# A change to a kernel

A Trainium2 kernel in raw Bass. Each change is traced through the code before it is run; then its result is given, and at the end why.

## The inputs

From the reference program:

~~~python
kernel_name = 'mk_adaln_d4_jaxref_r8_b0dc43'
~~~

The reference program's inputs, by name, type and shape:

~~~text
L0_attn_x: float32 [16, 256, 128]
L0_attn_w_qkv: float32 [128, 384]
L0_attn_w_out: float32 [128, 128]
L0_attn_bandha_gate: float32 [16, 8]
L0_ffn_gate_w: float32 [64, 128]
L0_ffn_gate_bias: float32 [64]
L0_ffn_w_gate: float32 [64, 128, 64]
L0_ffn_w_up: float32 [64, 128, 64]
L0_ffn_w_down: float32 [64, 64, 128]
L0_c: float32 [16, 128]
L0_wmod: float32 [128, 768]
L1_attn_Wq: float32 [128, 256]
L1_attn_Wk: float32 [128, 256]
L1_attn_Wv: float32 [128, 256]
L1_attn_Wo: float32 [256, 128]
L1_attn_lambda_q1: float32 [16, 8]
L1_attn_lambda_k1: float32 [16, 8]
L1_attn_lambda_q2: float32 [16, 8]
L1_attn_lambda_k2: float32 [16, 8]
L1_attn_rms_scale: float32 [16]
L1_ffn_Wfc_s: float32 [128, 512]
L1_ffn_bfc_s: float32 [512]
L1_ffn_Wproj_s: float32 [512, 128]
L1_ffn_bproj_s: float32 [128]
L1_ffn_Wr: float32 [128, 8]
L1_ffn_Wfc: float32 [8, 128, 512]
L1_ffn_bfc: float32 [8, 512]
L1_ffn_Wproj: float32 [8, 512, 128]
L1_ffn_bproj: float32 [8, 128]
L1_c: float32 [16, 128]
L1_wmod: float32 [128, 768]
L2_attn_Wq: float32 [128, 128]
L2_attn_bq: float32 [128]
L2_attn_Wk: float32 [8, 128]
L2_attn_Wv: float32 [8, 128]
L2_attn_bv: float32 [8]
L2_attn_Wo: float32 [128, 128]
L2_attn_bo: float32 [128]
L2_ffn_g1: float32 [128]
L2_ffn_g2: float32 [128]
L2_ffn_wq: float32 [128, 128]
L2_ffn_wk: float32 [128, 32]
L2_ffn_wv: float32 [128, 32]
L2_ffn_wo: float32 [128, 128]
L2_ffn_gate: float32 [128, 4]
L2_ffn_w1: float32 [4, 128, 384]
L2_ffn_w2: float32 [4, 384, 128]
L2_ffn_w3: float32 [4, 128, 384]
L2_c: float32 [16, 128]
L2_wmod: float32 [128, 768]
L3_attn_ln1_w: float32 [128]
L3_attn_ln1_b: float32 [128]
L3_attn_wq: float32 [128, 128]
L3_attn_bq: float32 [128]
L3_attn_wk: float32 [128, 128]
L3_attn_bk: float32 [128]
L3_attn_wv: float32 [128, 128]
L3_attn_bv: float32 [128]
L3_attn_wo: float32 [128, 128]
L3_attn_bo: float32 [128]
L3_attn_ln2_w: float32 [128]
L3_attn_ln2_b: float32 [128]
L3_attn_fc_w: float32 [128, 512]
L3_attn_fc_b: float32 [512]
L3_attn_proj_w: float32 [512, 128]
L3_attn_proj_b: float32 [128]
L3_ffn_w_router: float32 [8, 128]
L3_ffn_w1: float32 [8, 128, 176]
L3_ffn_w2: float32 [8, 176, 128]
L3_ffn_w3: float32 [8, 128, 176]
L3_c: float32 [16, 128]
L3_wmod: float32 [128, 768]
~~~

## The kernel

This version passes the check below. Parts that the changes do not touch are left out, as marked.

~~~python
from contextlib import ExitStack
import numpy as np
import concourse.bass as bass
from concourse import mybir
P = 128
F32 = mybir.dt.float32
BF16 = mybir.dt.bfloat16
ALU = mybir.AluOpType
ACT = mybir.ActivationFunctionType
AX = mybir.AxisListType.X
NB, T, D = 16, 256, 128
NTOK = NB * T
HD = 8
# ... lines 14 to 30 stand in the diff
    cos, sin = np.cos(ang), np.sin(ang)
    for r in range(P):
        d = r // 16 % HD
# ... lines 34 to 39 stand in the diff
        self.sems, self.free = {}, []
# ... lines 41 to 48 stand in the diff
        self.counts = {k: 0 for k in ("in", "act", "step", "run", "pos", "val", "t", "hi", "res", "mid", "lo", "z", "tm")}
        self.bank = [ctx.enter_context(nc.psum_tensor(f"bank{i}", [P, 512], F32)) for i in range(8)]
        self.ID = self.CST[:, C_ID:C_ID + P]
        self.MEAN = self.CST[:, C_MEAN:C_MEAN + P]
    def sb(self, name, shape, dt=F32, ctx=None):
        return (ctx or self.ctx).enter_context(self.nc.sbuf_tensor(name, shape, dt))
    def sem(self, name):
        if name not in self.sems:
            self.sems[name] = self.ctx.enter_context(self.nc.semaphore(name))
        return self.sems[name]
def start_phase(c, x_in):
# ... lines 60 to 62 left out
    with ExitStack() as ctx:
# ... lines 64 to 66 left out
        SG = c.sb("SGm", [P, 4, 2, NB], ctx=ctx)
# ... lines 68 to 70 left out
        const_ready, silu_ready, mod_mm, mod_copied, mod_done, sign_done = (
            c.sem(n) for n in ("const_ready", "silu_ready", "mod_mm", "mod_copied", "mod_done", "sign_done"))
# ... lines 73 to 92 left out
        def _(pe):
# ... lines 94 to 102 left out
            for l in range(4):
                for j in range(6):
                    m = pe.matmul(b[2][:, (l * 6 + j) * NB:(l * 6 + j + 1) * NB],
                                  WM[:, l, j * D:(j + 1) * D], SC[:, l, :], start=True, stop=True)
            m.then_inc(mod_mm, 1)
# ... lines 108 to 117 stand in the diff
            v.wait_ge(mod_mm, 1)
            v.tensor_copy(c.MOD[:, :, :, :].rearrange("p l j b -> p (l j b)"), b[2][:, 0:24 * NB]).then_inc(mod_copied, 1)
# ... lines 120 to 162 left out
        self.sem, self.base, self.per = sem, 0, 1
    def value(self, b, k=None):
        return b * self.per + (self.base + (self.per if k is None else k))
def after(eng, signal, b, k=None):
    value = signal.value(b, k)
    if not isinstance(value, int) or value > 0:
        eng.wait_ge(signal.sem, value)
# ... lines 170 to 180 left out
def attention_phase(c, cfg):
    nc, bank = c.nc, c.bank
    NH, HK, HV, VW = cfg["NH"], cfg["HK"], cfg["HV"], cfg["VW"]
    causal, rope, diff = cfg["causal"], cfg.get("rope"), cfg.get("diff")
    centered, eps = cfg["centered"], cfg["eps"]
    R = NH // 16
    KR = HD * min(HK, 16)
# ... lines 188 to 198 stand in the diff
    SRC, DST = cfg["src"], cfg["dst"]
    with ExitStack() as ctx:
# ... lines 201 to 208 stand in the diff
        RES = sb("RES", [P, 2, T])
# ... lines 210 to 230 stand in the diff
            CX2 = sb("CX2", [P, 2, 4, VW])
            LQ = sb("LQ", [P, 4, 16, HD])
# ... lines 233 to 254 stand in the diff
        f_ready = rope_ready if rope else qk_copied
        loads = [(WQ[:, :], cfg["wq"]), (WK[:, :], cfg["wk"]), (WV[:, :], cfg["wv"]),
# ... lines 257 to 259 left out
        if cfg.get("bv"):
            loads.append((BV[:, :], cfg["bv"]))
        if cfg.get("gate"):
            loads += [(HM[:, :], "headmask"), (OH[:, :], "phases"), (SG[:, :], cfg["gate"])]
# ... lines 264 to 269 stand in the diff
        def steps(eng, step):
            for t in range(-2, 2):
# ... lines 272 to 280 left out
        N_SCORES = cfg["score_slots"]
        heads_at = lambda h: range(*(min(max(k - L_SCORES, 0), N_SCORES) * NH // N_SCORES for k in (h, h + 1)))
# ... lines 283 to 293 stand in the diff
        def _(sp):
            for dst, src in loads:
# ... lines 296 to 314 stand in the diff
                            after(sp, ready, b, r + 1)
                            for n, pair in enumerate(PAIRS):
                                rows = slice(HD * n, HD * n + HD)
                                if pair[0] == a:
                                    sp.dma_start(QH[rows, j, 16 * r:16 * r + 16, :], SPL[:, r, a, 0, :]).then_inc(parts_sent[r].sem, 16)
                                if pair[1] == a:
                                    sp.dma_start(KH[rows, j, 16 * r:16 * r + min(HK, 16), :], SPL[0:KR, r, a, 1, :]).then_inc(parts_sent[r].sem, 16)
# ... lines 322 to 334 stand in the diff
                        b = t + 2
                        if h == L_POW:
# ... lines 337 to 344 left out
                        for r in range(R):
                            if h == L_SPLIT[r]:
                                after(pool, hi_ready, b, r + 1)
                                after(pool, lo_ready, b, r)
                                nc.gpsimd.tensor_tensor(RES[:, :, :], QKF[:, :, :], SPL[:, r, 0, :, :], ALU.subtract)\
                                    .then_inc(res_ready.sem, 1)
# ... lines 351 to 371 stand in the diff
            if diff:
# ... lines 373 to 379 stand in the diff
                for h in range(NH):
                    if has(2, t):
# ... lines 382 to 388 left out
                        if h == L_XN:
                            after(act, xn_ready, b)
                            after(act, v_ready, b - 1)
                            scale, shift = (c.MOD[:, l, 1, one(b)], c.MOD[:, l, 0, one(b)]) if centered else (COL[:, 3:4], 0.0)
                            nc.scalar.activation(H[:, :], XN[:, :], ACT.Identity, bias=shift, scale=scale).then_inc(h_ready.sem, 1)
                        if h == L_V + 1 and not cfg.get("bv"):
                            after(act, v_ready, b)
# ... lines 396 to 403 stand in the diff
                                after(act, parts_sent[r], b - 1)
                                nc.scalar.copy(SPL[:, r, 0, :, :], QKF[:, :, :]).then_inc(hi_ready.sem, 1)
                            if h == L_SPLIT[r] + 1:
                                after(act, res_ready, b, r + 1)
                                nc.scalar.copy(SPL[:, r, 1, :, :], RES[:, :, :]).then_inc(mid_ready.sem, 1)
# ... lines 409 to 422 stand in the diff
                            after(act, dif_ready, b)
                            nc.scalar.activation(CSQ[:, :, :, :], CX[:, (m - 1) % 3, :, :, :], ACT.Square).then_inc(csq_ready.sem, 1)
                        if h == L_CTT:
                            after(act, ctt_ready, b)
                            after(act, o_ready, b - 1)
                            nc.scalar.activation(CTT[:, :, :].rearrange("p r t -> p (r t)"), bank[7][:, 0:R2 * T], ACT.Identity,
# ... lines 429 to 441 stand in the diff
            pe.wait_ge(w_in, NW)
            if cfg.get("gate"):
                pe.wait_ge(sgm_ready, 1)
                pe.matmul(bank[6][:, 0:T], SGM[:, :], OH[:, :], start=True, stop=True).then_inc(gate_mm, 1)
                pe.wait_ge(gate_ready, 1)
            def scores(b, j, h):
# ... lines 448 to 499 stand in the diff
                        if h == L_MEAN and centered:
                            after(pe, v_copied, b - 1)
                            pe.matmul(bank[6][:, 0:T], c.MEAN, SRC[:, tok(b)], start=True, stop=True).then_inc(mean_ready.sem, 1)
                        if h == L_VAR:
                            after(pe, v_copied, b - 1)
                            after(pe, sq_ready, b)
                            for n in range(2):
                                mm = pe.matmul(bank[6][:, T + n:T + n + 1], SQ[:, n * P:(n + 1) * P], c.MEAN[:, 0:1],
                                               start=True, stop=True)
                            mm.then_inc(var_ready.sem, 1)
                        if h == L_BC:
                            after(pe, dg_ready, b)
                            for n in range(2):
                                mm = pe.matmul(bank[6][:, T + n * P:T + (n + 1) * P], c.ONES[:, :], DG[:, n, :], start=True, stop=True)
                            mm.then_inc(bc_ready.sem, 1)
                        for n in range(QK):
                            if h == L_QK + 2 * n * U:
                                after(pe, h_ready, b)
                                after(pe, qk_copied, b, n)
                                if rope:
                                    w = (WQ, WK)[n]
                                    pe.matmul(bank[6][:, 0:T], w[:, 0:P], H[:, :], start=True, stop=True)
                                    mm = pe.matmul(bank[6][:, T:2 * T], w[:, P:2 * P], H[:, :], start=True, stop=True)
                                else:
                                    pe.matmul(bank[6][:, 0:T], WQ[:, n * P:(n + 1) * P], H[:, :], start=True, stop=True)
                                    mm = pe.matmul(bank[6][0:KR, T:2 * T], WK[:, n * P:n * P + KR], H[:, :], start=True, stop=True)
                                mm.then_inc(qk_ready.sem, 1)
# ... lines 527 to 533 stand in the diff
                        for n in heads_at(h):
# ... lines 535 to 549 stand in the diff
                                if has(0, t):
                                    after(pe, cx_ready, t, 1)
                            else:
                                after(pe, cx_ready, b)
                            for n in range(2):
                                for r in range(R2):
                                    src = CX[:, (m - 1) % 3, n, :, :].rearrange("p h d -> p (h d)")[:, r * P:(r + 1) * P]
                                    mm = pe.transpose(bank[7][:, r * T + n * P:r * T + (n + 1) * P], src, c.ID)
                            mm.then_inc(ctt_ready.sem, 1)
                        if h == L_OUT:
                            after(pe, ctt_copied, b)
# ... lines 561 to 598 stand in the diff
                v.tensor_scalar(SGM[:, :], HM[:, :], SG[:, 0:1], None, ALU.mult).then_inc(sgm_ready, 1)
                v.wait_ge(gate_mm, 1)
                v.tensor_copy(GATE[:, :], bank[6][:, 0:T]).then_inc(gate_ready, 1)
            if diff:
# ... lines 603 to 605 left out
                v.wait_ge(le_ready, 1)
                v.scalar_tensor_tensor(NLAM[:, :], LE[:, 1, :], -0.8, LE[:, 0, :], ALU.add, ALU.subtract).then_inc(lam_ready, 1)
                v.tensor_scalar(COL[:, 2:3], COL[:, 2:3], 1.0 - 0.8, None, ALU.mult).then_inc(lam_ready, 1)
# ... lines 609 to 623 stand in the diff
                after(v, dif_ready, b, 2 * s + 1)
                v.tensor_tensor(CX2[:, :, :, :], o[:, :, :, 0:VW], scale, ALU.mult).then_inc(cx_ready.sem, 1)
                after(v, cx_ready, b, s + 1)
                v.tensor_tensor(CX[:, j, :, 2 * s:2 * s + 2, :], CX2[:, :, 0:4:2, :], CX2[:, :, 1:4:2, :], ALU.add).then_inc(dif_ready.sem, 1)
# ... lines 628 to 637 left out
            def step(t, m):
                for h in range(NH):
                    if has(2, t):
# ... lines 641 to 681 left out
                        if h == L_V + 1 and cfg.get("bv"):
                            after(v, v_ready, b)
# ... lines 684 to 693 stand in the diff
                            maxima(b, n)
                        if h == L_NMQ and causal:
# ... lines 696 to 705 stand in the diff
                            v.tensor_reduce(CM[:, :, :], CSQ[:, :, :, :], AX, ALU.add).then_inc(cm_ready.sem, 1)
                            after(v, cm_ready, b, 1)
                            v.tensor_scalar(CM[:, :, :], CM[:, :, :], 1.0 / VW, 1e-5, ALU.mult, ALU.add).then_inc(cm_ready.sem, 1)
# ... lines 709 to 713 left out
                        if h == L_TMP:
                            after(v, o_ready, b)
                            after(v, x_updated, b - 1)
                            if cfg.get("plain"):
                                v.tensor_copy(TMP[:, :], bank[7][:, 0:T]).then_inc(tmp_ready.sem, 1)
                            else:
                                v.tensor_scalar(TMP[:, :], bank[7][:, 0:T], COL[:, 1:2], c.MOD[:, l, 2, one(b)],
# ... lines 721 to 732 stand in the diff
    return slice(b * n, (b + 1) * n) if isinstance(b, int) else bass.ds(b * n, n)
def one(b):
    return slice(b, b + 1) if isinstance(b, int) else bass.ds(b, 1)
def norm_phase(c, cfg, NT, LG=None, prefetch=()):
    nc, bank, SRC, centered = c.nc, c.bank, cfg["nsrc"], cfg["ncentered"]
    E = cfg.get("E", 0) if LG is not None else 0
    with ExitStack() as ctx:
        sb = lambda name, shape, dt=F32: c.sb(cfg["name"] + "n" + name, shape, dt, ctx)
        XC, SQ, XN = sb("XC", [P, 4, T]), sb("SQ", [P, 2, T]), sb("XN", [P, T])
        H = sb("H", [P, 4, T])
        VE, RS, DG = sb("VE", [P, 2, 2]), sb("RS", [P, 2, 2]), sb("DG", [P, 2, 2, P])
        COL, WR = sb("COL", [P, 2]), sb("WR", [P, max(E, 1)])
        S = signals(c, n_mean=int(centered), n_xc=int(centered), n_sq=1, n_var=1, n_ve=1, n_rs=1, n_dg=1, n_bc=1, n_xn=1,
                    n_h=1, n_copied=1, n_logits=int(E > 0), n_lg=int(E > 0))
        mean, xc, sq, var, ve, rs, dg, bc, xn, hr, copied, logits, lg = S
        w_in = c.sem(cfg["name"] + "n_w_in")
        loads = ([(COL[:, 0:1], cfg["ngain"])] if cfg.get("ngain") else []) \
            + ([(COL[:, 1:2], cfg["nshift"])] if cfg.get("nshift") else []) + ([(WR[:, :], cfg["wr"])] if E else [])
        has = lambda stage, t: not isinstance(t, int) or 0 <= t + stage < NB
# ... lines 752 to 864 left out
def combine_phase(c, cfg, LG, CB3, CBF):
    nc, bank, E, name = c.nc, c.bank, cfg["E"], cfg["name"]
    N = NT_TILES
    G = 8
    with ExitStack() as ctx:
        sb = lambda nm, shape, dt=F32: c.sb(name + "c" + nm, shape, dt, ctx)
        PB, W = sb("PB", [P, N, E]), sb("W", [P, N, E])
# ... lines 872 to 875 left out
        EP = min(E, 32)
# ... lines 877 to 879 left out
        if E == 64:
# ... lines 881 to 883 left out
            RUN = sb("RUN", [P, N, E])
# ... lines 885 to 1035 left out
    nc, bank, name = c.nc, c.bank, cfg["name"]
# ... lines 1037 to 1049 left out
        sb = lambda nm, shape, dt=F32: c.sb(name + "e" + nm, shape, dt, ctx)
# ... lines 1051 to 1182 left out
def linear_attention_phase(c, NT):
    nc, bank = c.nc, c.bank
    N = NT_TILES
    with ExitStack() as ctx:
        sb = lambda nm, shape, dt=F32: c.sb("l" + nm, shape, dt, ctx)
        WQKV, BIAS, WO, BO = sb("WQKV", [P, 384]), sb("BIAS", [1, 384]), sb("WO", [P, P]), sb("BO", [P, 1])
        X, V, RL, EX, FQK = sb("X", [P, 2, P]), sb("V", [P, 2, P]), sb("RL", [P, 256]), sb("EX", [P, 256]), sb("F", [P, 2, 256])
        M1, M2 = sb("M1", [P, 2, 8, 8, 16]), sb("M2", [P, 16, 8, 8])
        KV, KS, NUM, DQ = sb("KV", [P, 8, 8]), sb("KS", [P, 8]), sb("NUM", [P, 16, 8]), sb("DQ", [P, 16, 8])
        DN, RD, AT, ATT = sb("DN", [P, 16]), sb("RD", [P, 16]), sb("AT", [P, 2, P]), sb("ATT", [P, P])
        w_in = c.sem("l_w_in")
        S = signals(c, l_x=1, l_p=1, l_v=1, l_rl=1, l_ex=1, l_f=1, l_m1=1, l_kv=1, l_ks=1, l_m2=1, l_num=1,
                    l_dq=1, l_dn=2, l_rd=1, l_at=1, l_t=1, l_att=1, l_o=1, l_y=1)
        xr, pr, vr, rl, ex, fr, m1, kv, ks, m2, num, dq, dn, rd, at, tr, att, orr, yr = S
        has = lambda stage, t: not isinstance(t, int) or 0 <= t + stage < N
# ... lines 1198 to 1308 left out
def ffn(c, cfg):
    with ExitStack() as ctx:
        sb = lambda nm, shape, dt=F32: c.sb(cfg["name"] + nm, shape, dt, ctx)
        NCH, E = cfg["NCH"], cfg.get("E")
# ... lines 1313 to 1315 left out
        w_in = c.sem(cfg["name"] + "w_in")
# ... lines 1317 to 1320 left out
        CBF = sb("CBF", [8, NTOK]) if cfg.get("ebias") else None
# ... lines 1322 to 1328 left out
def build(nc, ins, out):
    with ExitStack() as ctx:
# ... lines 1331 to 1349 left out
        attention_phase(c, dict(name="a4", score_slots=8, layer=2, centered=False, eps=rms["neps"], NH=16, HK=16, HV=4, VW=8, CW=128,
                                causal=True, rope=True, plain=True, gain="g1", wq="wq4", wk="wk4", wv="wv4", wo="wo4",
                                src=c.HT, dst=c.HT))
# ... lines 1353 to 1365 left out
def layout(x):
    f = lambda a: np.ascontiguousarray(np.asarray(a))
    heads = lambda w, n: f(w.reshape(-1, n // 16, 16, HD).transpose(0, 1, 3, 2).reshape(w.shape[0], -1))
    col = lambda a: f(np.asarray(a).reshape(-1, 1))
    i = {"consts": constants(), "x": f(x["L0_attn_x"]), "zero": np.zeros((P, 1), np.float32)}
    for l in range(4):
# ... lines 1372 to 1378 stand in the diff
        cycle = (5, 6, 7, 8)[h % 4]
# ... lines 1380 to 1383 left out
    i["wq1"], i["wk1"], i["wv1"] = heads(x["L1_attn_Wq"], 32), heads(x["L1_attn_Wk"], 32), f(x["L1_attn_Wv"])
    i["wo1"] = f(x["L1_attn_Wo"].reshape(2, P, D).transpose(1, 0, 2).reshape(P, 2 * D))
# ... lines 1386 to 1400 stand in the diff
    for n in ("ln1", "ln2"):
        i[n + "w"], i[n + "b"] = col(x[f"L3_attn_{n}_w"]), col(x[f"L3_attn_{n}_b"])
# ... lines 1403 to 1423 left out
def kernel(**inputs):
# ... lines 1425 to 1428 left out
    ins = {n: nc.dram_tensor(f"in_{n}", a.shape, mybir.dt.from_np(a.dtype), kind="ExternalInput").ap()
# ... lines 1430 to 1434 left out
~~~

## The check

Each version is built for the chip and then run in the instruction-level simulator with its race detector on. The run must end, and the outputs must be finite and agree with the reference within bounds. A version can fail by a data race, a semaphore race, a deadlock, NaN or inf, wrong values, a read of memory that it has not written, or a refusal by the build. The simulator fills memory that was never written with NaN and refuses most reads of bytes that still belong to an earlier tile.

## Change 1, to the kernel above

~~~diff
--- before.py
+++ after.py
@@ -14,17 +14,17 @@
 NEG = -1.0e30
 PAIRS = [(0, 0), (0, 1), (1, 0), (0, 2), (2, 0), (1, 1)]
 ROWS = HD * len(PAIRS)
-MROW = 66
-KROWS = MROW + 3
-C_ID, C_MEAN, C_MQ, C_MK, C_TRI, C_COS, C_SIN = 0, 128, 256, 384, 512, 640, 896
+MAX0 = ROWS
+ZERO0 = MAX0 + 2
+FREE = 65
+MBLK = 4
+C_ID, C_MEAN, C_TRI, C_COS, C_SIN = 0, 128, 256, 384, 640
 C_END = C_SIN + T
 def constants():
     c = np.zeros((P, C_END), np.float32)
     i = np.arange(P)
     c[:, C_ID:C_ID + P] = np.eye(P)
     c[:, C_MEAN:C_MEAN + P] = 1.0 / D
-    c[:, C_MQ:C_MQ + P] = np.where(i[None, :] > i[:, None], NEG, 0.0)
-    c[:, C_MK:C_MK + P] = np.where(i[:, None] > i[None, :], NEG, 0.0)
     c[:, C_TRI:C_TRI + P] = (i[:, None] < i[None, :])
     freq = (1.0 / 10000.0 ** (np.arange(0, HD, 2, dtype=np.float32) / HD)).astype(np.float32)
     ang = (np.arange(T, dtype=np.float32)[None, :] * freq[:, None]).astype(np.float32)
@@ -34,6 +34,22 @@
         c[r, C_COS:C_COS + T] = cos[d % 4]
         c[r, C_SIN:C_SIN + T] = sin[d % 4] * (-1.0 if d < 4 else 1.0)
     return c
+def mask_rows():
+    q, k = np.zeros((P - MAX0, P), np.float32), np.zeros((P - MAX0, P), np.float32)
+    i = np.arange(P)
+    blk, r = i // MBLK, (i % MBLK).astype(np.float32)
+    k[0:2] = 1.0
+    for n in range(P // MBLK - 1):
+        q[FREE - MAX0 + n] = blk == n
+        k[FREE - MAX0 + n] = NEG * (blk > n)
+    for n in range(P // MBLK):
+        q[96 - MAX0 + n] = (blk == n) * 2.0 ** (60 - 53 * r)
+        k[96 - MAX0 + n] = (blk == n) * -(2.0 ** (53 * r - 93))
+    return q, k
+def bits16(a):
+    u = np.ascontiguousarray(a, np.float32).view(np.uint32)
+    u = ((u + 0x7FFF + ((u >> 16) & 1)) >> 16).astype(np.uint16)
+    return np.ascontiguousarray(u).view(np.float32)
 class Chip:
     def __init__(self, nc, ctx, ins):
         self.nc, self.ctx, self.ins = nc, ctx, ins
@@ -41,8 +57,6 @@
         self.XT = self.sb("XT", [P, NTOK])
         self.HT = self.sb("HT", [P, NTOK])
         self.CST = self.sb("CST", [P, C_END])
-        self.IDB = self.sb("IDB", [P, P], BF16)
-        self.MASKS = self.sb("MASKS", [P, 2, 2, P], BF16)
         self.MOD = self.sb("MOD", [P, 4, 6, NB])
         self.HALF = self.sb("HALF", [P, 64])
         self.ONES = self.sb("ONES", [P, P])
@@ -108,10 +122,6 @@
         @block.vector
         def _(v):
             v.wait_ge(const_in, 16)
-            v.tensor_copy(c.IDB[:, :], c.ID).then_inc(const_ready, 1)
-            for k in range(2):
-                v.tensor_copy(c.MASKS[:, 0, k, :], c.CST[:, C_MQ:C_MQ + P]).then_inc(const_ready, 1)
-                v.tensor_copy(c.MASKS[:, 1, k, :], c.CST[:, C_MK:C_MK + P]).then_inc(const_ready, 1)
             for g in range(NG):
                 v.wait_ge(x_turned, g + 1)
                 v.tensor_copy(c.XT[:, g * G * P:(g + 1) * G * P], b[g % 2][:, :]).then_inc(x_copied, 1)
@@ -188,11 +198,17 @@
     QK = 2 if rope else R
     U = NH // 16
     DF = int(bool(diff))
-    NS = NH // 4
+    PK = 2 if VW == 8 else 1
+    NU = NH // 4
+    NS = NU // PK
+    SV = HV if PK == 1 or HV == 16 else 2 * HV
+    KROWS = P if causal else FREE
     R2 = cfg["CW"] // P
     OW = VW + 1
     kof = lambda h: h * HK // NH
     vof = lambda h: h * HV // NH
+    vslot = lambda h: vof(h) if PK == 1 else (h ^ 1 if HV == 16 else 2 * vof(h) + 1 - h % 2)
+    head = lambda p: p if PK == 1 else p // 8 * 8 + 2 * (p % 4) + p // 4 % 2
     NC = 3 * P if causal else 4 * P
     SCALE = float(HD) ** -0.5
     l = cfg["layer"]
@@ -201,8 +217,8 @@
         sb = lambda name, shape, dt=F32: c.sb(cfg["name"] + name, shape, dt, ctx)
         QH = sb("QH", [KROWS, 3, NH, T], BF16)
         KH = sb("KH", [KROWS, 3, HK, T], BF16)
-        VX = sb("VX", [P, 3, 2, HV, 32])
-        PR = sb("PR", [P, 4, NC])
+        VX = sb("VX", [P, 3, 2 * SV // PK, 2 * PK, 16])
+        PR = sb("PR", [P, 8, NC])
         XC, SQ, XN, H = (sb(n, [P, T]) for n in ("XC", "SQ", "XN", "H"))
         VE, RS, DG = sb("VE", [P, 2]), sb("RS", [P, 2]), sb("DG", [P, 2, P])
         QKF = sb("QKF", [P, 2, T])
@@ -210,21 +226,20 @@
         SPL = sb("SPL", [P, R, 3, 2, T], BF16)
         NM3 = sb("NM3", [P, NH, 3])
         NMQ = sb("NMQ", [P, 2, NH])
-        MF, MR = sb("MF", [NH, T]), sb("MR", [NH, T])
-        M3 = sb("M3", [NH, 3, T], BF16)
+        M2 = sb("M2", [NH, 2, T], BF16)
+        ZR = sb("ZR", [NH, T], BF16)
         CTS = sb("CTS", [P, 2, T])
-        RC = sb("RC", [P, 2, 4])
+        RC = sb("RC", [P, 2, 4 * PK])
         CX = sb("CX", [P, 3, 2, cfg["CW"] // VW, VW])
         CTT = sb("CTT", [P, R2, T])
         TMP = sb("TMP", [P, T])
-        ONE = sb("ONE", [3, T], BF16)
         WQ = sb("WQ", [P, (2 if rope else 1) * R * P])
         WK = sb("WK", [P, (2 if rope else 1) * (R * P if HK > 1 else HD)])
-        WV = sb("WV", [P, HV * VW])
+        WV = sb("WV", [P, SV * VW])
         WO = sb("WO", [P, R2, D])
         COL = sb("COL", [P, 4])
         if cfg.get("bv"):
-            BV = sb("BV", [P, HV * VW])
+            BV = sb("BV", [P, SV * VW])
         if cfg.get("gate"):
             HM, OH, SG, SGM, GATE = sb("HM", [P, P]), sb("OH", [P, T]), sb("SG", [P, 1]), sb("SGM", [P, P]), sb("GATE", [P, T])
         if diff:
@@ -233,22 +248,21 @@
             LS, LE, NLAM = sb("LS", [P, 2, 16]), sb("LE", [P, 2, 16]), sb("NLAM", [P, 16])
             CSQ = sb("CSQ", [P, 2, 16, VW])
             CM, CR = sb("CM", [P, 2, 16]), sb("CR", [P, 2, 16])
-        w_in, ones_in, zeroed, q_zeroed, vx_ones, sg_ready, sgm_ready, gate_mm, gate_ready, ls_ready, le_ready, lam_ready = (
-            c.sem(cfg["name"][0:2] + n) if n in ("w_in", "ones_in", "zeroed", "q_zeroed", "vx_ones") else c.sem(n)
-            for n in ("w_in", "ones_in", "zeroed", "q_zeroed", "vx_ones", "sg_ready", "sgm_ready", "gate_mm", "gate_ready",
+        w_in, zeroed, vx_ones, sg_ready, sgm_ready, gate_mm, gate_ready, ls_ready, le_ready, lam_ready = (
+            c.sem(cfg["name"][0:2] + n) if n in ("w_in", "zeroed", "vx_ones") else c.sem(n)
+            for n in ("w_in", "zeroed", "vx_ones", "sg_ready", "sgm_ready", "gate_mm", "gate_ready",
                       "ls_ready", "le_ready", "lam_ready"))
+        rows_in = [c.sem(cfg["name"][0:2] + f"rows_in{j}") for j in range(3)]
         S = signals(c, mean_ready=int(centered), xc_ready=int(centered), sq_ready=1, var_ready=1, ve_ready=1, rs_ready=1, dg_ready=1, bc_ready=1,
                     xn_ready=1, h_ready=1, qk_ready=QK, qk_copied=QK, half_ready=int(bool(rope)), rope_ready=int(bool(rope)),
-                    hi_ready=R, res_ready=R, mid_ready=R, lo_ready=R, parts_sent=16 * 12, parts_sent_1=16 * 12 * (R - 1),
-                    v_ready=1, v_copied=1, s_ready=NH, s_used=NH, nmq_ready=2 * int(causal), mt_ready=1, mf_ready=1,
-                    mhi_ready=1, mres_ready=1, mmid_ready=1, mlo_ready=1, m_sent=16 * 3,
-                    st_ready=NH, p_ready=NH, pv_done=NH, ct_ready=NS, t_ready=NS, rc_ready=NS, cx_ready=NS,
+                    hi_ready=R, res_ready=R, mid_ready=R, lo_ready=R, parts_sent=16 * 14, parts_sent_1=16 * 12 * (R - 1),
+                    v_ready=1, v_copied=1, s_ready=NH, s_used=NH, nmq_ready=2 * int(causal), mt_ready=1, mhi_ready=1, mlo_ready=1, m_sent=16 * 2,
+                    st_ready=NH, p_ready=NH, pv_done=NU, ct_ready=NS, t_ready=NS, rc_ready=NS, cx_ready=NS,
                     dif_ready=2 * NS * DF, csq_ready=DF, cm_ready=2 * DF, cr_ready=DF, cxn_ready=DF,
                     ctt_ready=1, ctt_copied=1, o_ready=1, tmp_ready=1, x_updated=1)
         (mean_ready, xc_ready, sq_ready, var_ready, ve_ready, rs_ready, dg_ready, bc_ready, xn_ready, h_ready, qk_ready,
          qk_copied, half_ready, rope_ready, hi_ready, res_ready, mid_ready, lo_ready, parts_sent_0, parts_sent_1,
-         v_ready, v_copied, s_ready, s_used, nmq_ready, mt_ready, mf_ready, mhi_ready, mres_ready,
-         mmid_ready, mlo_ready, m_sent, st_ready, p_ready, pv_done, ct_ready, t_ready, rc_ready,
+         v_ready, v_copied, s_ready, s_used, nmq_ready, mt_ready, mhi_ready, mlo_ready, m_sent, st_ready, p_ready, pv_done, ct_ready, t_ready, rc_ready,
          cx_ready, dif_ready, csq_ready, cm_ready, cr_ready, cxn_ready, ctt_ready, ctt_copied,
          o_ready, tmp_ready, x_updated) = S
         parts_sent = (parts_sent_0, parts_sent_1)[:R]
@@ -264,6 +278,12 @@
         if diff:
             loads += [(LQ[:, n, :, :].rearrange("p h d -> p (h d)"), f"lam{n}") for n in range(4)]
         NW = 16 * len(loads)
+        if PK == 2:
+            v_place = lambda j: VX[:, j, :, 1:3, 0:VW]
+            v_source = bank[6][:, 0:2 * SV * VW].rearrange("p (m a d) -> p m a d", a=2, d=VW)
+        else:
+            v_place = lambda j: VX[:, j, :, 0, 0:VW]
+            v_source = bank[6][:, 0:2 * SV * VW].rearrange("p (m d) -> p m d", d=VW)
         has = lambda stage, t: not isinstance(t, int) or 0 <= t + stage < NB
         tok = lambda b: slice(b * T, (b + 1) * T) if isinstance(b, int) else bass.ds(b * T, T)
         one = lambda b: slice(b, b + 1) if isinstance(b, int) else bass.ds(b, 1)
@@ -283,11 +303,14 @@
         L_NMQ = L_SCORES + N_SCORES
         L_MT = L_NMQ
         L_MSPLIT = L_MT + 1
-        L_LAST, L_COMBINE = 1, 2
-        L_CTT, L_OUT, L_TMP = (9, 10, 10) if diff else (3, 4, 5)
-        out_at = int(bool(diff))
-        turn_at = {4 * s + 7: s for s in range(NS - 1)}
-        S_MT = (L_MT - 8) // 4
+        burst_at = lambda h: ((h - 5) // 4 % NU, 0 if h >= 5 else -1) if h % 4 == 1 else None
+        copy_at = {(4 * PK * (s + 1) + 2) % NH: (s, (4 * PK * (s + 1) + 2) // NH) for s in range(NS)}
+        turn_at = {4 * PK * (s + 1) + 4: s for s in range(NS)}
+        late = lambda h, at: [(s, p // NH) for p, s in at.items() if p % NH == h]
+        L_LAST = 4 * PK * NS + 4 - NH
+        L_COMBINE = L_LAST + 2
+        L_CTT = L_COMBINE + 4 if diff else L_LAST + 2
+        L_OUT, L_TMP = L_CTT + 1, L_CTT + (1 if diff else 2)
         nc.disable_value_cache = True
         block = ctx.enter_context(nc.Block())
         @block.sync
@@ -296,19 +319,20 @@
                 sp.dma_start(dst, c.ins[src]).then_inc(w_in, 16)
             def send_maxima(t, m):
                 after(sp, mlo_ready, t + 1)
-                for a in range(3):
-                    sp.dma_start(QH[MROW + a:MROW + a + 1, (m + 1) % 3, :, :], M3[:, a, :]).then_inc(m_sent.sem, 16)
+                for a in range(2):
+                    sp.dma_start(QH[MAX0 + a:MAX0 + a + 1, (m + 1) % 3, :, :], M2[:, a, :]).then_inc(m_sent.sem, 16)
             def step(t, m):
-                if isinstance(t, int) and t <= 0:
-                    sp.wait_ge(zeroed, 4 + (t + 2))
-                    sp.wait_ge(q_zeroed, 1 + (t + 2))
-                    sp.dma_start(KH[MROW:KROWS, t + 2, :, :], ONE[:, :].unsqueeze(1).to_broadcast([3, HK, T])).then_inc(ones_in, 16)
+                if isinstance(t, int) and t == -2:
+                    sp.wait_ge(zeroed, 2)
                 if not has(2, t) and has(1, t):
                     send_maxima(t, m)
                 if has(2, t):
                     b, j = t + 2, (m + 2) % 3
                     for r in range(R):
-                        after(sp, pv_done, b - 3)
+                        after(sp, st_ready, b - 3)
+                        if r == 0:
+                            for a in range(2):
+                                sp.dma_start(QH[MAX0 + a:MAX0 + a + 1, j, :, :], ZR[:, :]).then_inc(parts_sent[0].sem, 16)
                         for a, ready in enumerate((hi_ready, mid_ready, lo_ready)):
                             if has(1, t) and r == R - 1 and a == 2:
                                 send_maxima(t, m)
@@ -322,13 +346,12 @@
             steps(sp, step)
         @block.gpsimd
         def _(pool):
-            nc.gpsimd.memset(ONE[:, :], 1.0).then_inc(zeroed, 1)
+            nc.gpsimd.memset(ZR[:, :], 0.0).then_inc(zeroed, 1)
             nc.gpsimd.memset(QKF[:, :, :], 0.0).then_inc(zeroed, 1)
             nc.gpsimd.memset(VX[:, :, :, :, :], 0.0).then_inc(zeroed, 1)
-            zero_k = lambda j: nc.gpsimd.memset(KH[:, j, :, :].rearrange("p h t -> p (h t)").bitcast(F32), 0.0).then_inc(zeroed, 1)
-            zero_k(0)
             pool.wait_ge(zeroed, 3)
-            nc.gpsimd.memset(VX[:, :, :, :, VW:OW], 1.0).then_inc(vx_ones, 1)
+            ones = VX[:, :, :, 1:3, VW:OW] if PK == 2 else VX[:, :, :, 1:2, 0:1]
+            nc.gpsimd.memset(ones, 1.0).then_inc(vx_ones, 1)
             def step(t, m):
                 for h in range(NH):
                     if has(2, t):
@@ -351,21 +374,17 @@
                                 after(pool, mid_ready, b, r + 1)
                                 nc.gpsimd.tensor_tensor(SPL[:, r, 2, :, :], RES[:, :, :], SPL[:, r, 1, :, :], ALU.subtract)\
                                     .then_inc(lo_ready.sem, 1)
-                    if has(1, t) and h == L_MSPLIT:
-                        b = t + 1
-                        after(pool, mhi_ready, b)
-                        nc.gpsimd.tensor_tensor(MR[:, :], MF[:, :], M3[:, 0, :], ALU.subtract).then_inc(mres_ready.sem, 1)
-                        after(pool, mmid_ready, b)
-                        nc.gpsimd.tensor_tensor(M3[:, 2, :], MR[:, :], M3[:, 1, :], ALU.subtract).then_inc(mlo_ready.sem, 1)
                     if diff and has(-1, t) and h == L_COMBINE:
                         after(pool, cm_ready, t - 1)
                         nc.gpsimd.tensor_tensor(CR[:, :, :].rearrange("p a h -> p (a h)"), CM[:, :, :].rearrange("p a h -> p (a h)"),
                                                 c.HALF[:, 0:32], ALU.pow).then_inc(cr_ready.sem, 1)
-                if isinstance(t, int) and t < 0:
-                    zero_k(t + 3)
             steps(pool, step)
         @block.scalar
         def _(act):
+            for j in range(3):
+                for dst, src, h, r in ((QH, "qrows", NH, ZERO0), (KH, "krows", HK, MAX0)):
+                    act.dma_start(dst[r:KROWS, j, :, :].bitcast(F32), c.ins[src][r - MAX0:KROWS - MAX0, :].unsqueeze(1).to_broadcast([KROWS - r, h, T // 2]))\
+                        .then_inc(rows_in[j], 16)
             if cfg.get("gate"):
                 act.wait_ge(w_in, NW)
                 nc.scalar.activation(SG[:, :], SG[:, :], ACT.Sigmoid).then_inc(sg_ready, 1)
@@ -373,7 +392,7 @@
                 act.wait_ge(ls_ready, 2)
                 nc.scalar.activation(LE[:, :, :], LS[:, :, :], ACT.Exp).then_inc(le_ready, 1)
             def copy_set(b, s):
-                after(act, pv_done, b, 4 * s + 4)
+                after(act, pv_done, b, PK * (s + 1))
                 after(act, t_ready, b, s - 1)
                 nc.scalar.copy(CTS[:, s % 2, :], bank[4 + s % 2][:, 0:T]).then_inc(ct_ready.sem, 1)
             def step(t, m):
@@ -396,8 +415,7 @@
                             if isinstance(t, int) and t == -2:
                                 act.wait_ge(vx_ones, 1)
                             after(act, pv_done, b - 3)
-                            nc.scalar.copy(VX[:, (m + 2) % 3, :, :, 0:VW],
-                                           bank[6][:, 0:2 * HV * VW].rearrange("p (n h d) -> p n h d", n=2, h=HV)).then_inc(v_copied.sem, 1)
+                            nc.scalar.copy(v_place((m + 2) % 3), v_source).then_inc(v_copied.sem, 1)
                         for r in range(R):
                             if h == L_SPLIT[r]:
                                 after(act, f_ready, b, None if rope else r + 1)
@@ -409,14 +427,8 @@
                     if has(1, t) and h == L_MSPLIT:
                         b = t + 1
                         after(act, mt_ready, b)
-                        after(act, mlo_ready, b - 1)
-                        nc.scalar.copy(MF[:, :], bank[7][0:NH, 0:T]).then_inc(mf_ready.sem, 1)
-                        after(act, mf_ready, b)
                         after(act, m_sent, b - 1)
-                        nc.scalar.copy(M3[:, 0, :], MF[:, :]).then_inc(mhi_ready.sem, 1)
-                    if has(1, t) and h == L_MSPLIT + 1:
-                        after(act, mres_ready, t + 1)
-                        nc.scalar.copy(M3[:, 1, :], MR[:, :]).then_inc(mmid_ready.sem, 1)
+                        nc.scalar.copy(M2[:, 0, :], bank[7][0:NH, 0:T]).then_inc(mhi_ready.sem, 1)
                     if has(-1, t):
                         b = t - 1
                         if diff and h == L_COMBINE:
@@ -429,13 +441,12 @@
                                                  scale=COL[:, 2:3] if diff else 1.0).then_inc(ctt_copied.sem, 1)
                     if has(0, t):
                         after(act, st_ready, t, h + 1)
-                        after(act, pv_done, t, h - 3)
-                        nc.scalar.activation(PR[:, h % 4, :], bank[2 + h % 2][:, 0:NC], ACT.Exp, scale=SCALE)\
+                        if h % 4 == 0:
+                            after(act, pv_done, t, h // 4 - 1)
+                        nc.scalar.activation(PR[:, h % 8, :], bank[2 + h % 2][:, 0:NC], ACT.Exp, scale=SCALE)\
                             .then_inc(p_ready.sem, 1)
-                        if h >= 6 and (h - 6) % 4 == 0:
-                            copy_set(t, (h - 6) // 4)
-                if has(0, t):
-                    copy_set(t, NS - 1)
+                    if h in copy_at and has(-copy_at[h][1], t):
+                        copy_set(t - copy_at[h][1], copy_at[h][0])
             steps(act, step)
         @block.tensor
         def _(pe):
@@ -448,52 +459,58 @@
                 after(pe, s_used, b, h - 1)
                 if h % 16 == 0:
                     after(pe, parts_sent[h // 16], b)
+                if h == 0 and isinstance(b, int) and b < 3:
+                    pe.wait_ge(rows_in[j], 32)
                 o = bank[h % 2]
-                q = lambda n: QH[0:MROW, j, h, n * P:(n + 1) * P]
-                k = KH[0:MROW, j, kof(h), :]
+                q = lambda n, rows=KROWS: QH[0:rows, j, h, n * P:(n + 1) * P]
+                k = lambda n, rows=KROWS: KH[0:rows, j, kof(h), n * P:(n + 1) * P]
                 if causal:
-                    pe.matmul(o[:, :].rearrange("p (n x) -> p n x", n=2)[:, :, 0:P], c.IDB[:, :], c.MASKS[:, 0, :, :],
-                              start=True, stop=False, skip_group_check=True)
-                    pe.matmul(o[:, 0:P], q(0), k[:, 0:P], start=False, stop=False, skip_group_check=True)
-                    mm = pe.matmul(o[:, P:3 * P], q(1), k, start=False, stop=True, skip_group_check=True)
+                    pe.matmul(o[:, 0:P], q(0), k(0), start=True, stop=True)
+                    pe.matmul(o[:, P:2 * P], q(1, FREE), k(0, FREE), start=True, stop=True)
+                    mm = pe.matmul(o[:, 2 * P:3 * P], q(1), k(1), start=True, stop=True)
                 else:
+                    k = KH[0:FREE, j, kof(h), :]
                     pe.matmul(o[:, 0:T], q(0), k, start=True, stop=True)
                     mm = pe.matmul(o[:, T:2 * T], q(1), k, start=True, stop=True)
                 mm.then_inc(s_ready.sem, 1)
-            def scores_t(b, j, h):
-                after(pe, p_ready, b, h - 1)
-                if h == 0:
+            def scores_t(b, j, p):
+                after(pe, p_ready, b, p - 1)
+                if p == 0:
                     after(pe, m_sent, b)
-                o = bank[2 + h % 2]
-                k = lambda n: KH[0:KROWS, j, kof(h), n * P:(n + 1) * P]
-                q = QH[0:KROWS, j, h, :]
+                h = head(p)
+                o = bank[2 + p % 2]
+                k = lambda n, rows=KROWS: KH[0:rows, j, kof(h), n * P:(n + 1) * P]
+                q = lambda n, rows=KROWS: QH[0:rows, j, h, n * P:(n + 1) * P]
                 if causal:
-                    pe.matmul(o[:, :].rearrange("p (n x) -> p n x", n=2)[:, :, 0:P], c.IDB[:, :], c.MASKS[:, 1, :, :],
-                              start=True, stop=False, skip_group_check=True)
-                    pe.matmul(o[:, 0:T], k(0), q, start=False, stop=False, skip_group_check=True)
-                    mm = pe.matmul(o[:, T:3 * P], k(1), q[:, P:T], start=False, stop=True, skip_group_check=True)
+                    pe.matmul(o[:, 0:P], k(0), q(0), start=True, stop=True)
+                    pe.matmul(o[:, P:2 * P], k(0, FREE), q(1, FREE), start=True, stop=True)
+                    mm = pe.matmul(o[:, 2 * P:3 * P], k(1), q(1), start=True, stop=True)
                 else:
+                    q = QH[0:FREE, j, h, :]
                     pe.matmul(o[:, 0:T], k(0), q, start=True, stop=True)
                     mm = pe.matmul(o[:, T:2 * T], k(1), q, start=True, stop=True)
                 mm.then_inc(st_ready.sem, 1)
-            def values(b, j, h):
-                g, s = h % 4, h // 4
-                after(pe, p_ready, b, h + 1)
-                if g == 0:
+            def values(b, j, u):
+                s, a = u // PK, u % PK
+                after(pe, p_ready, b, 4 * u + 4)
+                if a == 0:
                     after(pe, ct_ready, b, s - 1)
-                o = bank[4 + s % 2][32 * g:32 * g + 32, :]
-                v = lambda n: VX[:, j, n, vof(h), :]
-                pe.matmul(o[:, 0:T], v(0), PR[:, h % 4, 0:T], start=True, stop=False)
-                rest = (o[:, P:T], PR[:, h % 4, T:3 * P]) if causal else (o[:, 0:T], PR[:, h % 4, T:2 * T])
-                pe.matmul(rest[0], v(1), rest[1], start=False, stop=True).then_inc(pv_done.sem, 1)
+                for n in range(2):
+                    for g in range(4):
+                        p = 4 * u + g
+                        v = vslot(head(p))
+                        x = v % PK * 2
+                        w = VX[:, j, n * (SV // PK) + v // PK, x:x + 2, :].rearrange("p q x -> p (q x)")
+                        o = bank[4 + s % 2][32 * g:32 * g + 32, P if n and causal else 0:T]
+                        rhs = PR[:, p % 8, n * T:min(NC, n * T + T)]
+                        mm = pe.matmul(o, w, rhs, start=(a == 0 and n == 0), stop=(a == PK - 1 and n == 1), skip_group_check=True)
+                mm.then_inc(pv_done.sem, 1)
             def turn(b, s):
                 after(pe, ct_ready, b, s + 1)
                 for n in range(2):
                     mm = pe.transpose(bank[7][:, n * P:(n + 1) * P], CTS[:, s % 2, n * P:(n + 1) * P], c.ID)
                 mm.then_inc(t_ready.sem, 1)
             def step(t, m):
-                if isinstance(t, int) and t == 0:
-                    pe.wait_ge(ones_in, 48)
                 for h in range(NH):
                     if has(2, t):
                         b = t + 2
@@ -527,7 +544,7 @@
                         if h == L_V:
                             after(pe, qk_copied, b)
                             for n in range(2):
-                                mm = pe.matmul(bank[6][:, n * HV * VW:(n + 1) * HV * VW], H[:, n * P:(n + 1) * P], WV[:, :],
+                                mm = pe.matmul(bank[6][:, n * SV * VW:(n + 1) * SV * VW], H[:, n * P:(n + 1) * P], WV[:, :],
                                                start=True, stop=True)
                             mm.then_inc(v_ready.sem, 1)
                     if has(1, t):
@@ -535,15 +552,24 @@
                             scores(t + 1, (m + 1) % 3, n)
                     if has(0, t):
                         scores_t(t, m, h)
-                        if h >= 2:
-                            values(t, m, h - 2)
+                    if burst_at(h) and has(burst_at(h)[1], t):
+                        u, back = burst_at(h)
+                        values(t + back, (m + back) % 3, u)
+                    for s, back in late(h, turn_at):
+                        if has(-back, t):
+                            b = t - back
+                            if s == 0 and not diff:
+                                after(pe, tmp_ready, b - 1)
+                            else:
+                                after(pe, cx_ready, b, s)
+                            if s == (1 if diff else 0):
+                                after(pe, tmp_ready, b - 1)
+                            if 4 * PK * (s + 1) + 4 - 4 * PK < L_MT < 4 * PK * (s + 1) + 4 and has(1 - back, t):
+                                after(pe, mhi_ready, b + 1)
+                                after(pe, mlo_ready, b + 1)
+                            turn(b, s)
                     if has(-1, t):
                         b = t - 1
-                        if h == L_LAST:
-                            after(pe, cx_ready, b, NS - 1)
-                            if has(1, t):
-                                after(pe, mf_ready, b + 1)
-                            turn(b, NS - 1)
                         if h == L_CTT:
                             if diff:
                                 after(pe, cxn_ready, b)
@@ -561,38 +587,22 @@
                             for r in range(R2):
                                 mm = pe.matmul(bank[7][:, 0:T], WO[:, r, :], CTT[:, r, :], start=(r == 0), stop=(r == R2 - 1))
                             mm.then_inc(o_ready.sem, 1)
-                    if has(1, t):
-                        if h == L_MT:
-                            b = t + 1
-                            if causal:
-                                after(pe, nmq_ready, b)
-                            else:
-                                after(pe, s_used, b)
-                            if has(0, t):
-                                after(pe, cx_ready, t, S_MT + 1)
-                            for n in range(2):
-                                mm = pe.transpose(bank[7][0:NH, n * P:(n + 1) * P], NMQ[:, n, :], c.ID)
-                            mm.then_inc(mt_ready.sem, 1)
-                    if has(0, t):
-                        if h in turn_at:
-                            s = turn_at[h]
-                            if s == out_at:
-                                after(pe, tmp_ready, t - 1)
-                            elif s == 0:
-                                after(pe, cx_ready, t - 1)
-                            else:
-                                after(pe, cx_ready, t, s)
-                                if s == S_MT + 1 and has(1, t):
-                                    after(pe, mf_ready, t + 1)
-                            turn(t, s)
-                if has(0, t):
-                    values(t, m, NH - 2)
-                    values(t, m, NH - 1)
+                    if has(1, t) and h == L_MT:
+                        b = t + 1
+                        if causal:
+                            after(pe, nmq_ready, b)
+                        else:
+                            after(pe, s_used, b)
+                        if diff and has(0, t):
+                            after(pe, cx_ready, t, (L_MT - 8) // 4 + 1)
+                        if has(-1, t):
+                            after(pe, tmp_ready, t - 1)
+                        for n in range(2):
+                            mm = pe.transpose(bank[7][0:NH, n * P:(n + 1) * P], NMQ[:, n, :], c.ID)
+                        mm.then_inc(mt_ready.sem, 1)
             steps(pe, step)
         @block.vector
         def _(v):
-            zero_q = lambda j: v.memset(QH[:, j, :, :].rearrange("p h t -> p (h t)").bitcast(F32), 0.0).then_inc(q_zeroed, 1)
-            zero_q(0)
             v.wait_ge(w_in, NW)
             if cfg.get("gate"):
                 v.wait_ge(sg_ready, 1)
@@ -609,15 +619,15 @@
                 v.wait_ge(lam_ready, 2)
             def turned(b, j, s):
                 after(v, t_ready, b, s + 1)
-                o = bank[7][:, 0:T].rearrange("p (n g x) -> p n g x", n=2, g=4)
+                o = bank[7][:, 0:T].rearrange("p (n g x) -> p n g x", n=2, g=4 * PK)
                 after(v, cx_ready, b, s)
                 v.reciprocal(RC[:, :, :], o[:, :, :, VW:OW].rearrange("p n g x -> p n (g x)")).then_inc(rc_ready.sem, 1)
                 after(v, rc_ready, b, s + 1)
                 if s == 0:
                     after(v, ctt_ready, b - 3)
-                scale = RC[:, :, :].unsqueeze(3).to_broadcast([P, 2, 4, VW])
+                scale = RC[:, :, :].unsqueeze(3).to_broadcast([P, 2, 4 * PK, VW])
                 if not diff:
-                    v.tensor_tensor(CX[:, j, :, 4 * s:4 * s + 4, :], o[:, :, :, 0:VW], scale, ALU.mult).then_inc(cx_ready.sem, 1)
+                    v.tensor_tensor(CX[:, j, :, 8 * s:8 * s + 8, :], o[:, :, :, 0:VW], scale, ALU.mult).then_inc(cx_ready.sem, 1)
                     return
                 lam = NLAM[:, 2 * s:2 * s + 2].unsqueeze(1).to_broadcast([P, 2, 2])
                 v.tensor_tensor(RC[:, :, 1:4:2], RC[:, :, 1:4:2], lam, ALU.mult).then_inc(dif_ready.sem, 1)
@@ -684,10 +694,8 @@
                             if isinstance(t, int) and t == -2:
                                 v.wait_ge(vx_ones, 1)
                             after(v, pv_done, b - 3)
-                            vx = VX[:, (m + 2) % 3, :, :, 0:VW]
-                            src = bank[6][:, 0:2 * HV * VW].rearrange("p (n h d) -> p n h d", n=2, h=HV)
-                            bv = BV[:, :].rearrange("p (h d) -> p h d", h=HV).unsqueeze(1).to_broadcast([P, 2, HV, VW])
-                            v.tensor_tensor(vx, src, bv, ALU.add).then_inc(v_copied.sem, 1)
+                            bv = BV[:, :].rearrange("p (h d) -> p h d", h=SV).unsqueeze(1).to_broadcast([P, 2, SV, VW])
+                            v.tensor_tensor(v_place((m + 2) % 3), v_source, bv, ALU.add).then_inc(v_copied.sem, 1)
                     if has(1, t):
                         b = t + 1
                         for n in heads_at(h):
@@ -696,10 +704,11 @@
                             after(v, s_used, b)
                             v.tensor_copy(NMQ[:, 0, :], NM3[:, :, 0]).then_inc(nmq_ready.sem, 1)
                             v.tensor_tensor(NMQ[:, 1, :], NM3[:, :, 1], NM3[:, :, 2], ALU.min).then_inc(nmq_ready.sem, 1)
+                        if h == L_MSPLIT:
+                            after(v, mhi_ready, b)
+                            v.tensor_tensor(M2[:, 1, :], bank[7][0:NH, 0:T], M2[:, 0, :], ALU.subtract).then_inc(mlo_ready.sem, 1)
                     if has(-1, t):
                         b = t - 1
-                        if h == L_LAST:
-                            turned(b, (m - 1) % 3, NS - 1)
                         if diff and h == L_COMBINE:
                             after(v, csq_ready, b)
                             after(v, cr_ready, b - 1)
@@ -721,12 +730,9 @@
                                                 ALU.add, ALU.mult).then_inc(tmp_ready.sem, 1)
                             after(v, tmp_ready, b)
                             v.tensor_tensor(DST[:, tok(b)], DST[:, tok(b)], TMP[:, :], ALU.add).then_inc(x_updated.sem, 1)
-                    if has(0, t) and h - 1 in turn_at:
-                        turned(t, m, turn_at[h - 1])
-                if has(0, t) and NH - 1 in turn_at:
-                    turned(t, m, turn_at[NH - 1])
-                if isinstance(t, int) and t < 0:
-                    zero_q(t + 3)
+                    for s, back in late(h - 1, turn_at):
+                        if has(-back, t):
+                            turned(t - back, (m - back) % 3, s)
             steps(v, step)
     close(c, S)
 def tok(b, n=T):
@@ -1372,7 +1378,10 @@
         i[f"cT{l}"] = f(x[f"L{l}_c"].T)
         i[f"wmod{l}"] = f(x[f"L{l}_wmod"])
     w = x["L0_attn_w_qkv"]
-    i["wq0"], i["wk0"], i["wv0"], i["wo0"] = heads(w[:, 0:D], 16), heads(w[:, D:2 * D], 16), f(w[:, 2 * D:]), f(x["L0_attn_w_out"])
+    i["wq0"], i["wk0"], i["wo0"] = heads(w[:, 0:D], 16), heads(w[:, D:2 * D], 16), f(x["L0_attn_w_out"])
+    i["wv0"] = f(w[:, 2 * D:].reshape(D, 8, 2, HD)[:, :, ::-1].reshape(D, D))
+    qm, km = mask_rows()
+    i["qrows"], i["krows"] = bits16(np.tile(qm, 2)), bits16(np.tile(km, 2))
     i["gate0"] = col(x["L0_attn_bandha_gate"])
     hm, oh = np.zeros((P, P), np.float32), np.zeros((P, T), np.float32)
     for h in range(16):
@@ -1386,15 +1395,15 @@
     for n, key in enumerate(("q1", "k1", "q2", "k2")):
         i[f"lam{n}"] = f(np.broadcast_to(x[f"L1_attn_lambda_{key}"].reshape(1, -1), (P, 128)))
     i["cscale"] = col(np.tile(x["L1_attn_rms_scale"], 8))
-    i["wq2"], i["wk2"], i["wv2"], i["wo2"] = heads(x["L2_attn_Wq"].T, 16), f(x["L2_attn_Wk"].T), f(x["L2_attn_Wv"].T), f(x["L2_attn_Wo"].T)
+    i["wq2"], i["wk2"], i["wv2"], i["wo2"] = heads(x["L2_attn_Wq"].T, 16), f(x["L2_attn_Wk"].T), f(np.tile(x["L2_attn_Wv"].T, 2)), f(x["L2_attn_Wo"].T)
     i["bq2"] = col(x["L2_attn_bq"].reshape(16, 8).T)
-    i["bv2"] = f(np.broadcast_to(x["L2_attn_bv"], (P, 8)))
+    i["bv2"] = f(np.broadcast_to(np.tile(x["L2_attn_bv"], 2), (P, 16)))
     i["bo2"] = col(x["L2_attn_bo"])
     swap = lambda w: w.reshape(D, -1, 2, HD // 2)[:, :, ::-1].reshape(w.shape)
     wq, wk = x["L2_ffn_wq"], np.repeat(x["L2_ffn_wk"].reshape(D, 4, HD), 4, axis=1).reshape(D, -1)
     i["wq4"] = f(np.concatenate([heads(wq, 16), heads(swap(wq), 16)], 1))
     i["wk4"] = f(np.concatenate([heads(wk, 16), heads(swap(wk), 16)], 1))
-    i["wv4"], i["wo4"], i["g1"], i["g2"] = f(x["L2_ffn_wv"]), f(x["L2_ffn_wo"]), col(x["L2_ffn_g1"]), col(x["L2_ffn_g2"])
+    i["wv4"], i["wo4"], i["g1"], i["g2"] = f(np.repeat(x["L2_ffn_wv"].reshape(D, 4, 1, HD), 2, axis=2).reshape(D, -1)), f(x["L2_ffn_wo"]), col(x["L2_ffn_g1"]), col(x["L2_ffn_g2"])
     i["wqkv3"] = f(np.concatenate([x[f"L3_attn_w{k}"] for k in "qkv"], 1))
     i["bqkv3"] = f(np.concatenate([x[f"L3_attn_b{k}"] for k in "qkv"]).reshape(1, -1))
     i["wo3"], i["bo3"] = f(x["L3_attn_wo"]), col(x["L3_attn_bo"])
~~~

### Trace

1. Inventory, in diff order.
 - Constants: `MROW`, `C_MQ` and `C_MK` go; `MAX0`=48, `ZERO0`=50, `FREE`=65 and `MBLK`=4 arrive. `mask_rows` and `bits16` are new. `IDB` and `MASKS` go, with their `const_ready` increments.
 - Shapes: `PK`, `NU`, `SV`, `vslot`, `head`; `VX` regrouped; `PR` 8 slots; `M2` and `ZR` replace `MF`, `MR`, `M3`, `ONE`.
 - Semaphores: `rows_in{j}` added; `ones_in`, `q_zeroed`, `mf_ready`, `mres_ready`, `mmid_ready` removed; `parts_sent` 16*14; `m_sent` 16*2; `pv_done` NU.
 - Sync queue: `ZR` DMAs into `QH[48:50]`, counted on `parts_sent[0]`; the gate becomes `st_ready`.
 - GpSimd: zeroing of K and the maxima split go. ScalarE: mask row DMAs, copies at `copy_at`.
 - TensorE: masks folded into rows, `values` in bursts, late turns on bank 7. VectorE: `M2[:, 1]` and late `turned`. Host layouts of wv0, wv2, bv2, wv4.

2. Mask values. Rows 65 to 95 give `NEG` when the key block is later than the query block. Rows 96 to 127 give -(2^(53(r'-r)-33)) inside a block of four: -2^20 at distance 1, -2^126 at distance 3, -2^-33 on the diagonal. Can anything overflow? The factors run from 2^-99 to 2^66, all normal in bf16, and the largest product is 2^126, finite in fp32. A block that takes the `NEG` term takes no 2^126 term. Closed by `(blk == n)` in both factors.

3. Mask row DMA. `np.tile(qm, 2)` is [80, 256]; its bf16 bits viewed as fp32 are [80, 128], and the destination is [KROWS-r, h, T//2=128]. Every row has a writer: 0-47 the parts, 48-49 of Q `ZR`, 48-49 of K the ones in `krows`, the rest the two row DMAs. `pe.wait_ge(rows_in[j], 32)` matches two DMAs of 16 and runs for blocks 0, 1 and 2, which are t=-1, 0, 1, all integers from `range(-2, 2)`. Closed.

4. Scores. Causal columns stay q0k0, q1k0, q1k1 in `scores` and k0q0, k0q1, k1q1 in `scores_t`. The middle one uses 65 rows and skips the masks. Each matmul has `start=True` on separate columns; by the Trainium skill's PSUM page that clears bits and leaves data, so no sum is lost.

5. Head packing, PK=2. Pass a=0 takes even heads 0, 2, 4, 6, and `vslot` is odd, so x=2: slot 2 holds data, slot 3 zeros, giving output rows 0-15. Pass a=1 takes odd heads with x=0: slot 0 zeros, slot 1 data, giving rows 16-31. `wv0` is pair-swapped, matching `h ^ 1`; `wv4` is repeated and `wv2` tiled. `start=(a == 0 and n == 0)` fires once per 32-row quadrant. The turned order is head 0, 1, 2 and so on. For PK=1 the ones sit at slot 1, element 0, which is index VW=16. The bias form for layer 2 is [P,2,2,8] on both sides. Closed.

6. `PR` reuse. For h=0-3 the wait is `pv_done(t, -1)`, three bursts of the earlier block, which covers slots 0-3 (h=8-11). At h=4 it is `pv_done(t, 0)`, the fourth burst, issued by TensorE at h=1. At h=8 the first burst was issued at h=5 with `p_ready` 4. For NH=16 no circular wait appears. `VX` reuse waits for `pv_done` of b-3=t-1, whose last burst is at h=1 of step t.

7. Space for the largest phase (NH=32, with HK=32, HV=16, VW=16 and NC=512 taken from the weight layouts and the worst case). Chip tiles: 16384+16384+3584+1536+256+512=38656. `QH` 49152, `KH` 49152, `VX` 12288, `PR` 16384: 126976. The other common tiles are about 33000 and the diff tiles about 5200. The total is about 203800 bytes against about 208 KiB, so it fits. Hidden tiles are few.

8. `M2` and bank 7. ScalarE writes `M2[:, 0]` after `m_sent` b-1, VectorE reads bank 7 and writes `M2[:, 1]` after `mhi_ready`, and the Sync queue sends after `mlo_ready`. Both inputs have legal memories, with only one from PSUM. The `ZR` zeros must precede scores and maxima must follow them: `mt_ready` comes after `nmq_ready` or `s_used`. In the plain layout with two sets, the turn at h=4 of the next step precedes the transpose at L_MT, which waits `tmp_ready(t - 1)`. The exact L_MT is left out.

9. `parts_sent` counts. Before the change, the first increment for block b+1 followed `after(sp, ready, b, r + 1)` on `hi_ready`. ScalarE makes that increment only after `after(act, parts_sent[r], b - 1)`, so all of the earlier block's parts had landed. The new lines come earlier: `after(sp, st_ready, b - 3)`, then two `sp.dma_start(QH[MAX0 + a...], ZR)` with `.then_inc(parts_sent[0].sem, 16)`. Is anything else holding those two back?

10. By hand in the first phase (NH=16, R=1). At t=-2, b=0: `zeroed` reaches 2, two `ZR` DMAs go out, then hi, mid and lo parts, 12 more. The sum is 14*16=224, the value for `after(pe, parts_sent[0], 0)` and for ScalarE's hi copy of block 1. The last lo DMAs are only issued, not waited for. At t=-1, b=1: `st_ready(-2)` is not positive, so `after` emits no wait. The `zeroed` wait applies only at t=-2. `send_maxima` for block 0 stands later, at a=2. So the `ZR` DMAs of block 1 start at once behind block 0's lo DMAs and increment the same semaphore.

11. Does sharing one queue save it? The Trainium skill's DMA page says completion is not FIFO per issuing engine. It also says that two DMAs in flight on one semaphore let a later one's early engine increments fill an earlier one's count. Up to 16 DMAs, 256 increments, can contribute to a wait for 224. TensorE could pass while a lo part of block 0 is still landing in `QH` or `KH`, and ScalarE could overwrite `SPL` while it is being read.

12. Later trips. For block b+1 the gate is `st_ready(b-2)`, the transposed scores of block t. That says nothing about block b's parts, which TensorE awaits only in the next step's `scores`. The gap is structural. `m_sent` has no such gap: its next send follows `mlo_ready`, which descends from `after(act, m_sent, b - 1)`.

13. Other places. The `const_ready` increments removed in the start phase might feed a wait in lines left out; that cannot be settled here. Removing `ones_in` and `q_zeroed` takes their printed waits along.

14. Weighing. Masks, packing, bursts and space hold on the printed lines. The fault met first is at block 1 of the first attention phase: `ZR` increments of `parts_sent` that nothing orders after the wait for 224. It exists on every schedule as an unordered increment, and the stale `QH` or `SPL` access is only its possible consequence. The forecast is that the race detector reports a semaphore race.

Verdict before the run: it fails with a semaphore race (chance of passing: 10 in 100).

### Result

The version failed with a semaphore race.

~~~text
SemaphoreRace: PE (I-1841) waits for semaphore $149 parts_sent >= 224, which can be met by SP (I-220) (incremented it to 16), SP (I-221) (incremented it to 32), SP (I-223) (incremented it to 48), SP (I-224) (incremented it to 64), SP (I-225) (incremented it to 80), SP (I-226) (incremented it to 96), SP (I-227) (incremented it to 112), SP (I-228) (incremented it to 128), SP (I-230) (incremented it to 144), SP (I-231) (incremented it to 160), SP (I-232) (incremented it to 176), SP (I-233) (incremented it to 192), SP (I-235) (incremented it to 208), SP (I-236) (incremented it to 224) and also by SP (I-223) (incremented it to 48), SP (I-224) (incremented it to 64), SP (I-225) (incremented it to 80), SP (I-226) (incremented it to 96), SP (I-227) (incremented it to 112), SP (I-228) (incremented it to 128), SP (I-230) (incremented it to 144), SP (I-231) (incremented it to 160), SP (I-232) (incr
~~~

## Trying a fix

Step 10 found it. SP I-220 and I-221, values 16 and 32, fit block 0's `ZR` sends; PE I-1841 waits for 224. The second list is cut before block 1's senders. Moving behind `hi_ready` supplies the missing order and covers every block and phase.

~~~diff
--- before.py
+++ after.py
@@ -332,4 +332,5 @@
                         after(sp, st_ready, b - 3)
                         if r == 0:
+                            after(sp, hi_ready, b, 1)
                             for a in range(2):
                                 sp.dma_start(QH[MAX0 + a:MAX0 + a + 1, j, :, :], ZR[:, :]).then_inc(parts_sent[0].sem, 16)
~~~

ScalarE signals `hi_ready` for block b only after `parts_sent` of block b-1 is full, so the `ZR` increments now follow all that the 224 wait counted. SP met the same wait before its first part anyway, so no new cycle or count arises. The main risk is a fault hidden so far: the bank 7 waits depend on the left-out `L_MT`, and the new mask rows and bursts have not been run to the end. Chance of passing: 62 in 100.

The patched version passed the check.

The run confirms that the inserted wait removes the race in the simulator and that no second fault follows there; the patched version was not run on a chip. The patch cures the order itself and keeps `ZR` and its 224 count. It gives up the chance for the `ZR` sends to start before the hi copy. One separate semaphore for `ZR`, awaited by TensorE, would not be enough: block b+1's `ZR` sends would still stand only behind `st_ready` of block b-2, which does not order them after TensorE's wait for block b. With one semaphore for each of the three slots of `QH`, the next send on it would be that of block b+3, behind `st_ready` of block b, which TensorE signals after that wait (not run).

## Why change 1 failed

The rule comes from the DMA page of the Trainium skill: completion is not FIFO per issuing engine, and DMAs in flight on one semaphore can fill each other's count. Before the change, every send on `parts_sent` stood behind `hi_ready`, and so behind ScalarE's wait for the earlier block.

A chip would be exposed too: by the same page, TensorE could read `QH` or `KH` rows that have not landed (not run).

The trace in hindsight. The forecast was right, and by the real cause. Steps 9, 10 and 12 decided it and hold, and step 11 supplied the rule. The 224, the 256 for 16 DMAs, the mask exponents and the 38656 and 126976 byte sums recount correctly.

The space total in step 7 rests partly on an estimate for other tiles, step 8 on the left-out value of `L_MT`, and step 13 on whether left-out lines wait for `const_ready`. The patched version passes with those parts untouched, which settles all three for the check, though not for a chip.

To carry over. When a change adds DMA increments to a semaphore that is already counted per block, check that the first new increment of the next block is ordered after the wait that counts the previous block, or after all the increments which that wait counted. A wait on another signal gives that order if the signal descends from one of these, as `hi_ready` does and `st_ready` of block b-2 does not; the shared issuing queue alone does not give it.
